# A change to a kernel

A Trainium2 kernel in raw Bass. Each change is traced through the code before it is run; then its result is given, and at the end why.

## The kernel

This version passes the check below. Parts that the changes do not touch are left out, as marked.

~~~python
from contextlib import ExitStack
import concourse.bass as bass
from concourse import mybir
ALU = mybir.AluOpType
ACT = mybir.ActivationFunctionType
AX = mybir.AxisListType
F32 = mybir.dt.float32
F32R = mybir.dt.float32r
I32 = mybir.dt.int32
P = 128
N = 2048
D = 256
H = 8
HD = D // H
F = 4 * D
# ... lines 16 to 19 left out
NB = N // P
DC = D // P
FC = F // P
GT = 512
GB = GT // P
NG = N // GT
HG = P // HD
PAIR = 2 * P
NPAIR = N // PAIR
CH = 1024
UCH = 2 * N // CH
# ... lines 31 to 39 left out
SCALAR_FULLS = (1, 3, 5, 6, 7)
PV_LAG = 2
SUM_LAG = PV_LAG + HG
DEN_STEP = 2
PR = 4
MR = 16
CR = HG
FR = 4
POOL_LOW = (1, 3)
VECTOR_LOW = tuple(f for f in range(FC) if f not in POOL_LOW)
def program(nc, x, adj, nodemask, h_target, ln1_scale, ln1_bias, Wq, bq, Wk, bk, Wv, bv, Wo, bo,
            ln2_scale, ln2_bias, W1, W2, out):
    with ExitStack() as ctx:
        def sb(name, shape, dt=F32):
            return ctx.enter_context(nc.sbuf_tensor(name, shape, dt))
        def sem(name):
            return ctx.enter_context(nc.semaphore(name))
# ... lines 57 to 63 stand in the diff
        prob = sb("prob", [P, PR, N])
        probT = sb("probT", [P, 2, NB, PAIR])
        mask = sb("mask", [P, 2, 2, N])
        cpart = sb("cpart", [P, CR, PAIR])
        csum = sb("csum", [P, 2, PAIR])
        cin0 = sb("cin0", [P, DC, GT])
# ... lines 70 to 75 stand in the diff
        minhalf = sb("minhalf", [P, MR])
        minrow = sb("minrow", [P, MR // 2])
        denrow = sb("denrow", [P, 2, 2, H])
        rden = sb("rden", [P, NB, H])
        half_neg = sb("half_neg", [P, GB])
        nmask_i = sb("nmask_i", [NB, P], I32)
        nmask_r = sb("nmask_r", [NB, P])
        bias_r = sb("bias_r", [5 * DC, P])
        bias_c = sb("bias_c", [P, 3 * DC])
        nmaskf = sb("nmaskf", [P, NB])
        kbias = sb("kbias", [P, DC])
        qbias_s = sb("qbias_s", [P, DC])
        stats = sb("stats", [P, GB, 6])
        mv = sb("mv", [P, 2, GB, 2])
        vareps = sb("vareps", [P, 2, GB])
        rstd = sb("rstd", [P, 2, GB])
        xs = [prob[:, 0:2, :].rearrange("p a (b d) -> p (a b) d", d=D), probT[:, 0, :, :]]
# ... lines 93 to 101 stand in the diff
        ofs += 3 * D
        head_sel = spare[0:H, ofs:ofs + D]
        ofs += D
        small_f = spare[:, ofs:NB * PAIR]
        rest_bm = [csum[:, :, :].rearrange("p r t -> p (r t)"), cin0[:, 0, :], cin0[:, 1, :],
                   cpart[:, 0:2, :].rearrange("p r t -> p (r t)")]
        bias_m = [[prob[:, 3, g * GT:(g + 1) * GT] for g in range(NG)], rest_bm]
        ring_hl = mask[:, 1, :, :].rearrange("p a n -> p (a n)").bitcast(F32R).rearrange(
            "p (r s n) -> p r s n", r=FR, s=2)
        kring = qst[:, :, :, :].rearrange("p b h t -> p (b h t)").rearrange("p (r s n) -> p r s n", r=FR, s=2)
        NS = 2 * NG
# ... lines 113 to 124 stand in the diff
        w1h = q1[:, 0, :]
        w1l, w2h, w2l = (kst[:, h, :] for h in range(3))
        W1L_HEAD, W2H_HEAD, W2L_HEAD = range(3)
        hidTh, hidTl = (k1[:, 3 * N + s * DC * GT:3 * N + (s + 1) * DC * GT].rearrange("p (c n) -> p c n", c=DC)
                        for s in range(2))
        gelh, gell = (k1[:, 4 * N + s * FC * GT:4 * N + (s + 1) * FC * GT].rearrange("p (c n) -> p c n", c=FC)
                      for s in range(2))
        rdT = q1[0:H, 1, :].rearrange("p (g s n) -> p g s n", g=2, s=2)
        w1h_c, w1l_c = (w.rearrange("p (c f) -> p c f", c=DC) for w in (w1h, w1l))
        w2h_c, w2l_c = (w.rearrange("p (c d) -> p c d", c=FC) for w in (w2h, w2l))
        gel = prob[:, 0:2, :].rearrange("p a (c n) -> p (a c) n", n=GT)
        cin_rest = probT[:, :, :, :].rearrange("p b s t -> p (b s t)")[:, 0:DC * GT].rearrange(
            "p (c n) -> p c n", c=DC)
        cins = [cin0[:], cin1[:], cin2[:], cin_rest]
        m1 = mask[:, 1, :, :].rearrange("p a n -> p (a n)")
        s2_bc = m1[:, 0:D]
        b2_bc = m1[:, D:2 * D]
        bo_bc = m1[:, 2 * D:3 * D]
        hid = m1[:, 1024:2048].rearrange("p (b d) -> p b d", d=D)
        xres = m1[:, 3072:4096].rearrange("p (b d) -> p b d", d=D)
        ht2 = vals[:, 0:2 * GB, :]
        wo = m1[:, 2048:2048 + DC * D].rearrange("p (c n) -> p c n", c=DC)
        score = [ctx.enter_context(nc.psum_tensor(f"score{i}", [P, CH], F32)) for i in range(2)]
        trA = ctx.enter_context(nc.psum_tensor("trA", [P, GT], F32))
        trB = ctx.enter_context(nc.psum_tensor("trB", [P, GT], F32))
        pv = ctx.enter_context(nc.psum_tensor("pv", [P, GT], F32))
        trC = ctx.enter_context(nc.psum_tensor("trC", [P, GT], F32))
        ring = (trA, trB, trC)
# ... lines 153 to 159 stand in the diff
        s_wb = sem("bias_rows_loaded")
        s_wqs = sem("query_weights_scaled")
        s_mbi = sem("mask_spread_loaded")
        s_mb = sem("masked_bias_ready")
        s_neg = sem("mean_negated")
        s_ident = sem("identity_ready")
        s_brow = sem("bias_columns_loaded")
        s_browT = sem("bias_columns_turned")
        s_rowsf = sem("mask_as_float")
        s_rowsT = sem("mask_and_biases_turned")
        s_xin = [sem(f"group_loaded{g}") for g in range(2 * NG)]
        s_adj0 = sem("adj_loaded0")
        s_adj1 = sem("adj_loaded1")
        s_psel = sem("part_selector_ready")
        s_biases = sem("biases_copied")
        s_zero = sem("constants_zeroed")
        s_const = sem("constants_ready")
        s_stat = sem("stats_taken")
        s_mv1 = sem("moments_x")
        s_mv2 = sem("moments")
        s_pc = sem("pool_small_step")
# ... lines 181 to 187 stand in the diff
        s_vp = sem("values_projected")
        s_hi = sem("high_part")
        s_lo = sem("low_part")
        s_ve = sem("values_copied")
        s_parts = [sem(f"parts_stored{r}") for r in range(FR + 2)]
        s_kst = [sem(f"keys_stacked{g}") for g in range(NG)]
        s_own = sem("keys_copied_in_own_quadrant")
        s_bo = sem("value_bias_projected")
        s_bo1 = sem("output_bias_added")
# ... lines 197 to 203 stand in the diff
        s_qk = sem("scores_ready")
        s_mx = sem("minimum_taken")
        s_nm = sem("minimum_of_row")
        s_exp = sem("exp_done")
        s_trD = sem("transposed_for_vector")
        s_trA = sem("transposed_for_scalar")
        s_evD = sem("copied_by_vector")
        s_evA = sem("copied_by_scalar")
        s_pv = sem("context_summed")
        s_ctx = sem("context_copied")
        s_sum = sem("parts_summed")
        s_sumc = sem("sums_copied")
        s_cst = [sem(f"context_stored{r}") for r in range(2)]
        s_den = sem("denominators")
        s_wol = sem("output_weights_loaded")
        s_w3 = sem("ln2_and_bias_loaded")
        s_w1l = sem("ffn_weights1_loaded")
# ... lines 221 to 233 left out
        s_h2 = sem("residual_added")
# ... lines 235 to 252 left out
        def rows(a, g):
            return a.rearrange("(b p) d -> p b d", p=P)[:, g * GB:(g + 1) * GB, :]
# ... lines 255 to 267 left out
                    out[ring_index(u, j)] = ("v" if j in VECTOR_FULLS else "s", len(who) * u + who.index(j) + 1)
            for v in range(NPAIR * H // HG):
                out[sum_index(v)] = ("sum", v + 1)
            return out
        FILLS = fills()
        IN_BODY = {"v": len(VECTOR_FULLS) * BU, "s": len(SCALAR_FULLS) * BU, "sum": BU // HG}
        def wait_emptied(eng, i, at):
            first = isinstance(i, int) and i == 0
            before = at - RING
            if first and before not in FILLS:
                before -= RING
            if before < 0:
                return
            who, n = FILLS[before]
            s = {"v": s_evD, "s": s_evA, "sum": s_sumc}[who]
            wait(eng, s, n if first else (i - 1) * IN_BODY[who] + n)
# ... lines 284 to 289 stand in the diff
        def sources_until(k):
            return sum(1 for j in SOURCES if j <= k)
        def targets_until(k):
            return k + 1 - sources_until(k)
        def tokens(k):
            return xs[k // NG][:, k % NG * GB:(k % NG + 1) * GB, :]
        def turned(k):
            return turned_ring[:, k % 2, :, :]
        def slice_of(k, c):
            return ((sources_until(k) if is_source(k) else targets_until(k)) - 1) * DC + c
        QUERY_SLOTS = (0, 1, 2, 3, 0, 1, 4, 5)
        def slot_of(k, c):
            return slice_of(k, c) % FR if is_source(k) else QUERY_SLOTS[slice_of(k, c)]
        def split_halves(k, c):
            r = slot_of(k, c)
            if r < FR:
# ... lines 306 to 323 left out
                        "(h d) n -> d h n", d=HD)).then_inc(s_qst[b], 16)
        @block.sync
        def _(sp):
            def load_rows(k):
                kind, g = STEPS[k]
                sp.dma_start(tokens(k), rows(x if kind == "s" else h_target, g)).then_inc(s_xin[k], 16)
            def load_weights(j, w, s):
                sp.dma_start(wqkv[:, j, :, :], w.rearrange("(c p) n -> p c n", p=P)).then_inc(s, 16)
            sp.dma_start(nmask_i[:], nodemask.rearrange("(b p) -> b p", p=P)).then_inc(s_rows, 16)
            load_rows(0)
            load_rows(1)
            for r, b in enumerate((bq, bk, ln1_bias, bv, ln1_scale)):
                sp.dma_start(bias_r[DC * r:DC * (r + 1), :], b.rearrange("(c p) -> c p", p=P)).then_inc(s_brow, 16)
            load_weights(0, Wq, s_wq)
            sp.dma_start(mask_i, nodemask.rearrange("(a n) -> a n", a=1).to_broadcast([P, N])
                         ).then_inc(s_mbi, 16)
# ... lines 340 to 346 stand in the diff
            for r, b in enumerate((bo, ln1_bias)):
                sp.dma_start(brow[:, r, :], b.rearrange("(a d) -> a d", a=1)).then_inc(s_wb, 16)
            load_adj(sp, 0, s_adj0)
            for k in range(NG + 1, len(STEPS)):
                load_rows(k)
            def stack_keys(k):
                g = STEPS[k][1]
                r = slice_of(k, 0) % FR
                sp.wait_ge(s_lo, DC * (k + 1))
                for turn in range(1, 4):
                    for hh in range(HG):
                        quad = (hh + turn) % 4
                        sp.dma_start(
                            kst[HD * quad:HD * (quad + 1), hh:H:HG, g * GT:(g + 1) * GT].bitcast(F32),
                            kring[HD * hh:HD * (hh + 1), r:r + DC, KEY_QUADRANTS[quad], :].bitcast(F32)
                        ).then_inc(s_kst[g], 16)
            def store_queries(k):
                g = STEPS[k][1]
                for c in range(DC):
                    sp.wait_ge(s_lo, DC * k + c + 1)
# ... lines 367 to 375 stand in the diff
            for g in range(0, NG, 2):
                sp.wait_ge(s_kst[g], 16 * 3 * HG)
            sp.wait_ge(s_own, HG * (NG - 1))
            for r, n in enumerate(stored_until(DC)):
# ... lines 380 to 389 stand in the diff
                sp.wait_ge(s_parts[r], 16 * n)
            for g in range(1, NG, 2):
                sp.wait_ge(s_kst[g], 16 * 3 * HG)
            sp.wait_ge(s_own, HG * NG)
            load_adj(sp, 1, s_adj1)
            load_queries(sp, 1, 1)
            def store(i, v):
                p, c = v // DC, v % DC
                pair = i * PAIRS_IN_BODY + p
                sp.wait_ge(s_sumc, i * (BU // HG) + v + 1)
                sp.nop(nofuse=True)
                sp.dma_start(ctx_scr[c * P:(c + 1) * P, bass.ds(pair * PAIR, PAIR)],
                             csum[:, v % 2, :]).then_inc(s_cst[v % 2], 16)
            def refill(i, p):
                pair = i * PAIRS_IN_BODY + p
                sp.wait_ge(s_mx, pair * PCH + PCH)
                sp.nop(nofuse=True)
                load_adj(sp, pair + 2, (s_adj0, s_adj1)[p])
                sp.wait_ge(s_qk, pair * PCH + PCH)
                sp.nop(nofuse=True)
                load_queries(sp, pair + 2, p)
            def load_context(g):
                sp.dma_start(cins[g], ctx_scr[:, g * GT:(g + 1) * GT].rearrange("(c p) n -> p c n", p=P)
                             ).then_inc(s_cin[g], 16)
            def load_ahead():
                sp.wait_ge(s_mx, (NPAIR - 1) * PCH)
                for j, (w, s) in enumerate(((W1, s_w1l), (W2, s_w2l))):
                    sp.dma_start(w12[:, j, :].rearrange("p (c f) -> p c f", f=w.shape[1]),
                                 w.rearrange("(c p) f -> p c f", p=P)).then_inc(s, 16)
                sp.wait_ge(s_cst[0], 16 * (NPAIR - 1))
# ... lines 420 to 426 stand in the diff
                        store(i, DC * p - 1)
                    store(i, DC * p)
                    if not last:
                        refill(i, p)
            body(0, True, False)
            with sp.Fori(1, TRIPS - 1) as i:
                body(i, False, False)
            i = TRIPS - 1
            store(i, -1)
            store(i, 0)
            load_ahead()
            store(i, 1)
            store(i, 2)
            sp.wait_ge(s_mx, NPAIR * PCH)
            sp.dma_start(wo, Wo.rearrange("(c p) n -> p c n", p=P)).then_inc(s_wol, 16)
            sp.wait_ge(s_bst, 16)
            for dst, v in ((s2_bc, ln2_scale), (b2_bc, ln2_bias), (bo_bc, bias_scr)):
                sp.dma_start(dst, v.rearrange("(a d) -> a d", a=1).to_broadcast([P, D])).then_inc(s_w3, 16)
            store(TRIPS, -1)
            for r in range(2):
                sp.wait_ge(s_cst[r], 16 * (NPAIR * DC // 2))
            load_context(NG - 1)
            for g in range(NG):
                if g >= 1:
                    sp.wait_ge(s_out, 16 * g)
# ... lines 452 to 458 stand in the diff
            for j in range(GB):
                sp.wait_ge(s_y2, GB * (NG - 1) + j + 1)
                sp.dma_start(rows(out, NG - 1)[:, j, :], xres[:, j, :]).then_inc(s_out, 16)
            sp.wait_ge(s_out, 16 * (NG - 1 + GB))
        @block.gpsimd
        def _(pool):
            pool.memset(ident[:], 0.0).then_inc(s_zero, 1)
            pool.memset(head_sel, 0.0).then_inc(s_zero, 1)
            pool.memset(half_neg[:], -0.5).then_inc(s_const, 1)
            pool.wait_ge(s_zero, 1)
            pool.affine_select(out=ident[:], in_=ident[:], compare_op=ALU.not_equal, fill=1.0, base=0,
                               pattern=[[-1, P]], channel_multiplier=1).then_inc(s_ident, 1)
            pool.wait_ge(s_rows, 16)
            pool.tensor_scalar(nmask_r[:], nmask_i[:], 1.0, None, ALU.is_equal).then_inc(s_rowsf, 1)
            pool.wait_ge(s_zero, 2)
            pool.affine_select(out=head_sel.rearrange("h (g d) -> h g d", d=HD),
# ... lines 475 to 480 left out
            def small(ins):
                step[0] += 1
                ins.then_inc(s_pc, 1)
                pool.wait_ge(s_pc, step[0])
            def root(k):
                g = STEPS[k][1]
                pool.wait_ge(s_mv2, GB * (k + 1))
                if is_source(k):
                    pool.wait_ge(s_mv1, GB * sources_until(k))
                    small(pool.tensor_scalar(eps_x[:, k, :], mv_x[:, k, :, 1], EPS, EPS, ALU.add, ALU.mult))
                    small(pool.tensor_tensor(var_h[:, k, :], mv_h[:, k, :, 1], eps_x[:, k, :], ALU.add))
                else:
                    small(pool.tensor_scalar(var_h[:, k, :], mv_h[:, k, :, 1], EPS, None, ALU.add))
                small(pool.tensor_tensor(root_h[:, k, :], var_h[:, k, :], half_neg[:], ALU.pow))
                if k == 0:
                    pool.wait_ge(s_rowsT, 2)
# ... lines 497 to 509 stand in the diff
                pool.wait_ge(s, count)
                pool.nop(nofuse=True)
                pool.tensor_scalar(a, a.bitcast(I32), 0.0, NEG, ALU.is_equal, ALU.mult).then_inc(s_m, 1)
            WPIECES, SPLITS, SPLIT_FROM = 8, 3, 4
            def split_weights(j, low, k):
                w = N // WPIECES
                at = slice(k * w, (k + 1) * w)
                hi, lo = ((w1h, w1l), (w2h, w2l))[j]
                s, loaded = ((s_w1s, s_w1l), (s_w2s, s_w2l))[j]
                done = (NPAIR - 1) * PCH
                if not low:
                    if k == 0:
                        pool.wait_ge(loaded, 16)
                        pool.wait_ge(s_qk, done + (j and UCH * (W2H_HEAD + 1)))
                    pool.tensor_copy(hi[:, at], w12[:, j, at]).then_inc(s, 1)
                else:
                    if k == 0:
                        pool.wait_ge(s_qk, done + UCH * ((W1L_HEAD, W2L_HEAD)[j] + 1))
                        pool.wait_ge(s, WPIECES)
                    pool.tensor_tensor(lo[:, at], w12[:, j, at], hi[:, at].bitcast(F32), ALU.subtract).then_inc(s, 1)
            def stack_own(k, roots):
                g = STEPS[k][1]
                r = slice_of(k, 0) % FR
                pool.wait_ge(s_lo, DC * (k + 1))
                pool.wait_ge(s_r2, roots)
                for hh in range(HG):
                    at = slice(HD * hh, HD * (hh + 1))
                    pool.tensor_copy(kst[at, hh:H:HG, g * GT:(g + 1) * GT],
                                     kring[at, r:r + DC, KEY_QUADRANTS[hh], :]).then_inc(s_own, 1)
                pool.wait_ge(s_own, HG * (g + 1))
            for k in range(len(STEPS)):
# ... lines 541 to 551 stand in the diff
                    pp = (p - 1) % 2
                    fresh = not (last and p == 1)
                    pool.wait_ge(s_mx, i * BCH + 2 * t + 2)
                    if t >= MR // 2 or not (isinstance(i, int) and i == 0):
                        pool.wait_ge(s_exp, i * (BCH // 2) + t - MR // 2 + 1)
                    pool.nop(nofuse=True)
                    pool.tensor_scalar(minrow[:, t % (MR // 2):t % (MR // 2) + 1],
                                       minhalf[:, 2 * t % MR:2 * t % MR + 1],
                                       minhalf[:, (2 * t + 1) % MR:(2 * t + 1) % MR + 1], None,
                                       ALU.min).then_inc(s_nm, 1)
                    if fresh and 5 <= j < 5 + PIECES // 2:
                        load = 16 * (i + 2) if p == 1 else 16 * (i + 1)
                        for k in (2 * (j - 5), 2 * (j - 5) + 1):
                            convert(pp, k, (s_adj0, s_adj1)[pp], load)
                    if last and p == 1 and j >= SPLIT_FROM:
                        for n in range(SPLITS * (j - SPLIT_FROM), SPLITS * (j - SPLIT_FROM + 1)):
                            if n < 4 * WPIECES:
                                split_weights(n // (2 * WPIECES), n // WPIECES % 2, n % WPIECES)
            body(0, False)
# ... lines 571 to 576 stand in the diff
                small3(pool.tensor_scalar(vareps[:, b, :], mv[:, b, :, 1], EPS, None, ALU.add))
                if g >= 2:
                    pool.wait_ge(s_n2, GB * (g - 1))
                pool.tensor_tensor(rstd[:, b, :], vareps[:, b, :], half_neg[:], ALU.pow).then_inc(s_r3, 1)
            step3 = [0]
            def small3(ins):
                step3[0] += 1
                ins.then_inc(s_p3, 1)
                pool.wait_ge(s_p3, step3[0])
            def add_x(g):
                for j in range(GB):
                    pool.wait_ge(s_y1, GB * g + j + 1)
                    pool.wait_ge(s_xr, 16 * (g + 1))
                    pool.tensor_tensor(xres[:, j, :], xres[:, j, :], ht2[:, g % 2 * GB + j, :], ALU.add).then_inc(s_y2, 1)
            def gelu_low(g):
                for f in POOL_LOW:
                    pool.wait_ge(s_g, 2 * (FC * g + f + 1))
# ... lines 594 to 603 stand in the diff
            act.wait_ge(s_browT, 1)
            act.activation(qbias_s[:], bank[6][:, 0:DC], ACT.Copy, scale=QSCALE).then_inc(s_biases, 1)
            act.activation(kbias[:], bank[6][:, DC:2 * DC], ACT.Copy).then_inc(s_biases, 1)
            act.activation(bias_c[:], bank[6][:, 2 * DC:5 * DC], ACT.Copy).then_inc(s_biases, 1)
            def relu(k):
                n = sources_until(k)
                act.wait_ge(s_neg, n - 1)
                for j in range(GB):
                    t = tokens(k)[:, j, :]
                    act.activation(t, t, ACT.Relu, bias=nmean_x[:, k, j:j + 1]).then_inc(s_relu, 1)
            def normalise(k):
                act.wait_ge(s_r2, k + 1)
                for j in range(GB):
                    t = tokens(k)[:, j, :]
                    act.activation(t, t, ACT.Identity, bias=nbias_h[:, k, j:j + 1],
                                   scale=rstd_h[:, k, j:j + 1]).then_inc(s_xn, 1)
            def high(k, c):
                act.wait_ge(s_prj, DC * k + c + 1)
# ... lines 622 to 629 left out
            def copy_values(k, half):
                at = STEPS[k][1] * GB + 2 * half
                act.wait_ge(s_vp, 2 * (sources_until(k) - 1) + half + 1)
                act.activation(vals[:, at:at + 2, :], bank[4 + half].rearrange("p (b d) -> p b d", d=D),
# ... lines 634 to 636 left out
            act.activation(wqkv[:, 0, :, :], wqkv[:, 0, :, :], ACT.Copy, scale=QSCALE).then_inc(s_wqs, 1)
            normalise(1)
            relu(2)
            for k in range(len(STEPS)):
                high(k, 0)
                high(k, 1)
                if k in SOURCES:
# ... lines 644 to 646 left out
                if k == LAST_SOURCE:
                    normalise(k + 2)
                if is_source(k):
                    copy_values(k, 0)
                    copy_values(k, 1)
                if k == LAST_SOURCE:
                    normalise(k + 3)
            def exps(i, t):
                p, c, h = t // (ROWS * H), t % ROWS, t // ROWS % H
                wait(act, s_nm, i * (BCH // 2) + t + 1)
                if t % (ROWS * H) == 0:
                    wait(act, s_den, i * PAIRS_IN_BODY + p - 1)
                a = prob[:, (t + PR // 2) % PR, :]
                act.activation(a, a, ACT.Exp, bias=minrow[:, t % (MR // 2):t % (MR // 2) + 1], scale=-1.0,
                               accum_out=denrow[:, p % 2, c, h:h + 1]).then_inc(s_exp, 1)
            def copy_full(i, u, j):
                at = SCALAR_FULLS.index(j)
# ... lines 664 to 670 stand in the diff
                wait(act, s_trA, (i * BU + u) * len(SCALAR_FULLS) + at + 1)
                c, b = j // 4, j % 4 * 4
                act.activation(
                    probT[:, u % 2, b:b + 4, c * P:(c + 1) * P],
                    ring[ring_index(u, j) % RING][:].rearrange("p (s t) -> p s t", t=P), ACT.Copy).then_inc(s_evA, 1)
            def copy_context(i, u):
                wait(act, s_pv, i * BU + u + 1)
                if u % HG == 0:
                    wait(act, s_sum, i * (BU // HG) + u // HG)
                act.activation(cpart[:, u % CR, :], pv[:, 0:PAIR], ACT.Copy).then_inc(s_ctx, 1)
            def step(i, w, first, over):
                def due(lag):
                    return not (first and w < lag) and not (over and w >= lag)
                if due(1):
                    exps(i, ROWS * (w - 1) + 1)
                    copy_full(i, w - 1, 3)
                if due(0):
# ... lines 688 to 708 left out
            def mask3(g):
                for j in range(GB):
# ... lines 711 to 713 left out
                    act.activation(ht2[:, g % 2 * GB + j, :], hid[:, j, :], ACT.Copy,
                                   scale=nmaskf[:, g * GB + j:g * GB + j + 1]).then_inc(s_n3, 1)
# ... lines 716 to 739 left out
        def _(dve):
            count = [0]
            def moments(k, src_stats, dst, s_dst):
                for j in range(GB):
                    dve.bn_stats(src_stats[:, j, :], tokens(k)[:, j, :]).then_inc(s_stat, 1)
# ... lines 745 to 748 left out
            def moments_x(k):
# ... lines 750 to 753 left out
                moments(k, stats_x, mv_x, s_mv1)
                dve.wait_ge(s_mv1, GB * n)
                if k == SOURCES[0]:
                    for j in range(GB):
                        t = tokens(k)[:, j, :]
                        dve.tensor_scalar(t, t, mv_x[:, k, j, 0:1], 0.0, ALU.subtract, ALU.max).then_inc(s_relu, 1)
                else:
                    dve.tensor_scalar(nmean_x[:, k, :], mv_x[:, k, :, 0], -1.0, None, ALU.mult).then_inc(s_neg, 1)
            def moments_h(k):
# ... lines 763 to 768 left out
                moments(k, stats_h, mv_h, s_mv2)
            def masked_bias(g):
# ... lines 771 to 773 left out
                for c in reversed(range(DC)):
                    dve.tensor_scalar(bias_m[c][g], mask_i[:, g * GT:(g + 1) * GT], 1.0, bias_c[:, c:c + 1],
                                      ALU.is_equal, ALU.mult).then_inc(s_mb, 1)
            def shift(k):
                g = STEPS[k][1]
                dve.wait_ge(s_mb, DC * (g + 1))
                for c in range(DC):
                    dve.wait_ge(s_tp, DC * k + c + 1)
# ... lines 782 to 784 left out
                    dve.scalar_tensor_tensor(turned(k)[:, c, :], bank[c], bias_c[:, 2 * DC + c:2 * DC + c + 1],
                                             bias_m[c][g], ALU.mult, ALU.add).then_inc(s_tc, 1)
            def low(k):
                for c in range(DC):
                    dve.wait_ge(s_hi, DC * k + c + 1)
                    halves = split_halves(k, c)
                    dve.scalar_tensor_tensor(halves[:, 1, :], projection(k, c),
                                             (kbias if is_source(k) else qbias_s)[:, c:c + 1],
                                             halves[:, 0, :].bitcast(F32), ALU.add, ALU.subtract).then_inc(s_lo, 1)
            def output_bias():
                dve.wait_ge(s_wb, 48)
                dve.wait_ge(s_bo, 1)
                dve.tensor_tensor(brow[:, 2, :], bank[4][0:1, 0:D], brow[:, 0, :], ALU.add).then_inc(s_bo1, 1)
                dve.wait_ge(s_bo1, 1)
                dve.tensor_tensor(brow[:, 2, :], brow[:, 2, :], brow[:, 1, :], ALU.add).then_inc(s_bo2, 1)
            dve.wait_ge(s_rowsT, 1)
            dve.tensor_copy(nmaskf[:], bank[7][:, 0:NB]).then_inc(s_rowsT, 1)
# ... lines 802 to 828 left out
            dve.wait_ge(s_const, 2)
            dve.tensor_copy(head_sel_r[:], head_sel).then_inc(s_hsel, 1)
            dve.tensor_reduce(part_sel[:], ident[:].rearrange("p (j d) -> p d j", d=HD), AX.X,
                              ALU.add).then_inc(s_psel, 1)
            dve.wait_ge(s_adj0, 16)
            m0 = mask[:, 0, :, :].rearrange("p a n -> p (a n)")
            dve.tensor_scalar(m0, m0.bitcast(I32), 0.0, NEG, ALU.is_equal, ALU.mult).then_inc(s_m0, 1)
            shift(5)
            shift(6)
            low(5)
            shift(7)
            low(6)
            low(7)
            dve.wait_ge(s_prj, DC * len(STEPS))
            def copy_full(i, u, j):
                at = VECTOR_FULLS.index(j)
# ... lines 845 to 851 stand in the diff
                wait(dve, s_trD, (i * BU + u) * len(VECTOR_FULLS) + at + 1)
                c, b = j // 4, j % 4 * 4
                dve.tensor_copy(
                    probT[:, u % 2, b:b + 4, c * P:(c + 1) * P],
                    ring[ring_index(u, j) % RING][:].rearrange("p (s t) -> p s t", t=P)).then_inc(s_evD, 1)
            def masked_min(i, n):
                t, half = n // 2, n % 2
                p, c = n // PCH, (n % UCH) // 2
                if n % PCH == 0:
                    if isinstance(i, int) and i == 0 and n == 0:
                        dve.wait_ge(s_m0, 1)
# ... lines 863 to 869 stand in the diff
                dve.tensor_tensor_reduce(
                    out=prob[:, (t + PR // 2) % PR, half * CH:(half + 1) * CH], in0=score[n % 2][:],
                    in1=mask[:, p % 2, c, half * CH:(half + 1) * CH], scale=1.0, scalar=HUGE,
                    op0=ALU.add, op1=ALU.min, accum_out=minhalf[:, n % MR:n % MR + 1]).then_inc(s_mx, 1)
            def copy_sum(i, v):
                wait(dve, s_sum, i * (BU // HG) + v + 1)
                wait(dve, s_cst[v % 2], 16 * (i * (BU // HG // 2) + v // 2))
                dve.tensor_copy(csum[:, v % 2, :], ring[sum_index(v) % RING][:, 0:PAIR]).then_inc(s_sumc, 1)
            def denominators(i, p):
                pair = i * PAIRS_IN_BODY + p
                wait(dve, s_exp, (pair + 1) * ROWS * H)
                d = denrow[:, p % 2, :, :].rearrange("p b h -> p (b h)")
                o = rden[:].rearrange("p b h -> p (b h)")[:, bass.ds(pair * 2 * H, 2 * H)]
                dve.reciprocal(o, d).then_inc(s_den, 1)
            def step(i, w, first, over):
                def due(lag):
# ... lines 886 to 909 left out
            def rden_low(g):
                dve.wait_ge(s_rtc, g + 1)
                b = g if g < 2 else 4 + g
                dve.tensor_tensor(rdT[:, g % 2, 1, :], bank[b][0:H, :], rdT[:, g % 2, 0, :].bitcast(F32),
                                  ALU.subtract).then_inc(s_rtl, 1)
            def normalise(g):
                dve.wait_ge(s_cin[g], 16)
                for c in range(DC):
                    dve.wait_ge(s_rb, DC * g + c + 1)
                    dve.tensor_tensor(cins[g][:, c, :], bank[2 + c], cins[g][:, c, :],
                                      ALU.mult).then_inc(s_cn, 1)
            def middle(g):
                for j in range(GB):
                    dve.wait_ge(s_wo, GB * g + 2 * (j // 2) + 2)
                    if g == 0 and j == 0:
                        dve.wait_ge(s_w3, 16 * 3)
                    if g >= 1:
                        dve.wait_ge(s_n3, GB * g)
                    dve.tensor_tensor(hid[:, j, :], bank[j // 2][:, D * (j % 2):D * (j % 2) + D], bo_bc,
                                      ALU.add).then_inc(s_h1, 1)
                gelu_low(g - 1, 0)
                gelu_low(g - 1, 1)
# ... lines 932 to 940 stand in the diff
                for j in range(GB):
                    dve.wait_ge(s_h2, GB * g + j + 1)
                    if g >= 1:
                        dve.wait_ge(s_mv3, GB * g)
                    dve.bn_stats(stats[:, j, :], hid[:, j, :]).then_inc(s_st3, 1)
                gelu_low(g - 1, 4)
                for j in range(GB):
                    dve.wait_ge(s_st3, GB * g + j + 1)
                    dve.bn_aggr(mv[:, b, j, :], stats[:, j, :]).then_inc(s_mv3, 1)
                gelu_low(g - 1, 5)
                gelu_low(g - 1, 6)
                gelu_low(g - 1, 7)
                if g == 0:
                    normalise(1)
                dve.wait_ge(s_mv3, GB * (g + 1))
                for j in range(GB):
                    dve.scalar_tensor_tensor(hid[:, j, :], hid[:, j, :], mv[:, b, j, 0:1], s2_bc,
                                             ALU.subtract, ALU.mult).then_inc(s_n1, 1)
# ... lines 959 to 961 left out
                for j in range(GB):
                    dve.wait_ge(s_n1, GB * g + j + 1)
                    dve.scalar_tensor_tensor(hid[:, j, :], hid[:, j, :], rstd[:, b, j:j + 1], b2_bc,
                                             ALU.mult, ALU.add).then_inc(s_n2, 1)
            def back(g, j):
                if g >= 0:
                    dve.wait_ge(s_f2, GB * g + j + 1)
                    r = ht2[:, g % 2 * GB + j, :]
                    dve.tensor_tensor(r, bank[6 + j % 2][:, 0:D], r, ALU.add).then_inc(s_y1, 1)
            def hidden_low(g):
                for c in range(DC):
                    dve.wait_ge(s_c3, DC * g + c + 1)
                    dve.tensor_tensor(hidTl[:, c, :], bank[2 + c], hidTh[:, c, :].bitcast(F32),
                                      ALU.subtract).then_inc(s_c3l, 1)
            def gelu_low(g, f):
                if g >= 0 and f not in POOL_LOW:
                    dve.wait_ge(s_g, 2 * (FC * g + f + 1))
                    dve.tensor_tensor(gell[:, f, :], gel[:, f, :],
                                      gelh[:, f, :].bitcast(F32), ALU.subtract).then_inc(s_gl, 1)
# ... lines 981 to 1006 left out
        def _(pe):
# ... lines 1008 to 1012 left out
            def turn(k):
                for c in range(DC):
                    wait(pe, s_tc, DC * (k - 1) + c + 1)
                    for j in range(GB):
                        if c == 0:
                            pe.wait_ge(s_xn, GB * k + j + 1)
                        mm = pe.transpose(bank[c][:, j * P:(j + 1) * P], tokens(k)[:, j, c * P:(c + 1) * P],
                                          ident[:])
                    mm.then_inc(s_tp, 1)
            def project(k, m):
                w = wqkv[:, 1 if is_source(k) else 0, :, :]
                if k == 0:
                    pe.wait_ge(s_wqs, 1)
                if k == SOURCES[0]:
# ... lines 1027 to 1035 left out
            def project_values(k, half):
# ... lines 1037 to 1040 left out
                if k == SOURCES[1] and half == 0:
                    pe.wait_ge(s_bo1, 1)
                for j in (2 * half, 2 * half + 1):
                    for c in range(DC):
                        mm = pe.matmul(bank[4 + half][:, j % 2 * D:(j % 2 + 1) * D],
                                       turned(k)[:, c, j * P:(j + 1) * P],
                                       wqkv[:, 2, c, :], start=(c == 0), stop=(c == DC - 1))
                mm.then_inc(s_vp, 1)
            def output_bias():
                pe.wait_ge(s_wb, 48)
                pe.wait_ge(s_ve, 1)
                for c in range(DC):
                    mm = pe.matmul(bank[4][0:1, 0:D], bias_c[:, DC + c:DC + c + 1], wo_early[:, c, :],
# ... lines 1054 to 1064 left out
            for k in SOURCES[1:]:
                project(k, 0)
                project(k, 1)
                if k == SOURCES[1]:
# ... lines 1069 to 1089 left out
            def turn_probs(i, u, j):
                mine, who = (s_trD, VECTOR_FULLS) if j in VECTOR_FULLS else (s_trA, SCALAR_FULLS)
                t = ROWS * u + j // 4
                if isinstance(i, int) and i == 0 and u == 0 and j == 0:
                    pe.wait_ge(s_lo, len(STEPS) * DC)
# ... lines 1095 to 1157 left out
            pe.wait_ge(s_tc, len(STEPS) * DC)
            pe.wait_ge(s_lo, (len(STEPS) - 1) * DC)
# ... lines 1160 to 1184 left out
            def project_out(g):
# ... lines 1186 to 1191 left out
                for j in range(GB):
                    for c in range(DC):
                        mm = pe.matmul(bank[j // 2][:, D * (j % 2):D * (j % 2) + D],
# ... lines 1195 to 1228 left out
            def ffn2(g, js):
# ... lines 1230 to 1233 left out
                for j in js:
                    if GB * g + j >= 2:
                        pe.wait_ge(s_y1, GB * g + j - 1)
                    for f in range(FC):
# ... lines 1238 to 1243 left out
                        mm = split_products(bank[6 + j % 2][:, 0:D],
# ... lines 1245 to 1285 left out
def kernel(**inputs):
# ... lines 1287 to 1291 left out
    for name in _INS:
        a = np.ascontiguousarray(inputs[name])
        arrays[f"in_{name}"] = a
        args.append(nc.dram_tensor(f"in_{name}", a.shape, mybir.dt.from_np(a.dtype), kind="ExternalInput").ap())
    out = nc.dram_tensor("out_0", (N, D), F32, kind="ExternalOutput").ap()
# ... lines 1297 to 1299 left out
~~~

## The check

Each version is built for the chip and then run in the instruction-level simulator with its race detector on. The run must end, and the outputs must be finite and agree with the reference within bounds. A version can fail by a data race, a semaphore race, a deadlock, NaN or inf, wrong values, a read of memory that it has not written, or a refusal by the build. The simulator fills memory that was never written with NaN and refuses most reads of bytes that still belong to an earlier tile.

## Change 1, to the kernel above

~~~diff
--- before.py
+++ after.py
@@ -57,7 +57,6 @@
         parts_scr = nc.dram_tensor("parts_scr", (2, D, N), F32).ap()
         bias_scr = nc.dram_tensor("bias_scr", (D,), F32).ap()
         ctx_scr = nc.dram_tensor("ctx_scr", (D, N), F32).ap()
-        ht_scr = nc.dram_tensor("ht_scr", (N, D), F32).ap()
         kst = sb("kst", [P, H, N], F32R)
         qst = sb("qst", [P, 2, H, PAIR], F32R)
         vals = sb("vals", [P, NB, D])
@@ -70,6 +69,9 @@
         cin1 = sb("cin1", [P, DC, GT])
         cin2 = sb("cin2", [P, DC, GT])
         htin = sb("htin", [P, GB, D])
+        s1_row = sb("s1_row", [P, D])
+        mv_t = sb("mv_t", [P, 2 * NG, GB, 2])
+        rstd_t = sb("rstd_t", [P, 2 * NG, GB])
         ident = sb("ident", [P, P])
         part_sel = sb("part_sel", [P, HD])
         head_sel_r = sb("head_sel_r", [H, D], F32R)
@@ -93,9 +95,8 @@
         turned_ring = prob[:, 2, :].rearrange("p (r c n) -> p r c n", r=2, c=DC)
         mask_i = prob[:, 3, :].bitcast(I32)
         spare = probT[:, 1, :, :].rearrange("p b t -> p (b t)")
-        s1_bc = spare[:, 0:D]
-        wqkv = spare[:, D:D + 3 * DC * D].rearrange("p (w c n) -> p w c n", w=3, c=DC)
-        ofs = D + 3 * DC * D
+        wqkv = spare[:, 0:3 * DC * D].rearrange("p (w c n) -> p w c n", w=3, c=DC)
+        ofs = 3 * DC * D
         wo_early = spare[:, ofs:ofs + DC * D].rearrange("p (c n) -> p c n", c=DC)
         ofs += DC * D
         brow = spare[0:1, ofs:ofs + 3 * D].rearrange("p (r n) -> p r n", r=3)
@@ -113,12 +114,12 @@
         stats_x = small_f[:, 0:6 * GB].rearrange("p (b s) -> p b s", s=6)
         stats_h = small_f[:, 6 * GB:12 * GB].rearrange("p (b s) -> p b s", s=6)
         ofs = 12 * GB
-        mv_x, mv_h = (small_f[:, ofs + a * NS * GB * 2:ofs + (a + 1) * NS * GB * 2].rearrange(
-            "p (k b s) -> p k b s", k=NS, s=2) for a in range(2))
-        ofs += 4 * NS * GB
-        eps_x, var_h, root_h, rstd_h, mean_r, nbias_h, nmean_x = (
+        mv_x = small_f[:, ofs:ofs + NS * GB * 2].rearrange("p (k b s) -> p k b s", k=NS, s=2)
+        ofs += 2 * NS * GB
+        eps_x, var_h, root_h, mean_r, nbias_h, nmean_x = (
             small_f[:, ofs + a * NS * GB:ofs + (a + 1) * NS * GB].rearrange("p (k b) -> p k b", k=NS)
-            for a in range(7))
+            for a in range(6))
+        mv_h, rstd_h = mv_t[:, :, :, :], rstd_t[:, :, :]
         w12 = mask[:, 0, :, :]
         k1 = kst[:, :, :].rearrange("p h n -> p (h n)")
         q1 = qst[:, :, :, :].rearrange("p b h t -> p b (h t)")
@@ -153,7 +154,7 @@
         bank = [score[0][:, 0:GT], score[0][:, GT:CH], score[1][:, 0:GT], score[1][:, GT:CH],
                 trA[:, :], trB[:, :], pv[:, :], trC[:, :]]
         s_rows = sem("mask_and_biases_loaded")
-        s_w1 = sem("ln1_loaded")
+        s_w1 = sem("ln1_scale_loaded")
         s_wq = sem("query_weights_loaded")
         s_wk = sem("key_weights_loaded")
         s_wv = sem("value_weights_loaded")
@@ -181,7 +182,7 @@
         s_r2 = sem("rstd_ready")
         s_relu = sem("relu_done")
         s_xn = sem("normalised")
-        s_sc = sem("scaled")
+        s_res = sem("residual_scaled")
         s_tp = sem("rows_transposed")
         s_tc = sem("transposes_shifted")
         s_prj = sem("projected")
@@ -197,7 +198,6 @@
         s_bo2 = sem("output_bias_ready")
         s_bst = sem("output_bias_stored")
         s_qst = [sem(f"queries_stacked{b}") for b in range(2)]
-        s_hts = sem("targets_stored")
         s_htin = sem("targets_loaded")
         s_m0 = sem("first_mask_ready")
         s_m = sem("mask_ready")
@@ -284,6 +284,7 @@
         block = ctx.enter_context(nc.Block())
         STEPS = [("t", 0)] + [("s", g) for g in range(NG)] + [("t", g) for g in range(1, NG)]
         SOURCES = [k for k, (kind, _) in enumerate(STEPS) if kind == "s"]
+        TARGETS = [k for k, (kind, _) in enumerate(STEPS) if kind == "t"]
         LAST_SOURCE = SOURCES[-1]
         def is_source(k):
             return STEPS[k][0] == "s"
@@ -340,7 +341,6 @@
             load_rows(2)
             load_weights(1, Wk, s_wk)
             load_weights(2, Wv, s_wv)
-            sp.dma_start(s1_bc, ln1_scale.rearrange("(a d) -> a d", a=1).to_broadcast([P, D])).then_inc(s_w1, 16)
             load_rows(3)
             load_rows(4)
             sp.dma_start(wo_early, Wo.rearrange("(c p) n -> p c n", p=P)).then_inc(s_wb, 16)
@@ -367,9 +367,6 @@
                     sp.dma_start(
                         parts_scr[:, c * P:(c + 1) * P, g * GT:(g + 1) * GT].rearrange("s p n -> p s n"),
                         split_halves(k, c).bitcast(F32)).then_inc(s_parts[slot_of(k, c)], 16)
-            def store_target(k):
-                sp.wait_ge(s_sc, GB * targets_until(k))
-                sp.dma_start(rows(ht_scr, STEPS[k][1]), tokens(k)).then_inc(s_hts, 16)
             store_queries(0)
             for k in SOURCES[:-1]:
                 stack_keys(k)
@@ -380,10 +377,8 @@
                 wait(sp, s_parts[r], 16 * n)
             load_queries(sp, 0, 0)
             stack_keys(LAST_SOURCE)
-            store_target(0)
             for k in range(LAST_SOURCE + 1, len(STEPS)):
                 store_queries(k)
-                store_target(k)
             sp.wait_ge(s_bo2, 1)
             sp.dma_start(bias_scr.rearrange("(a d) -> a d", a=1), brow[:, 2, :]).then_inc(s_bst, 16)
             for r, n in enumerate(stored_until(DC * NG)):
@@ -420,7 +415,9 @@
                 sp.wait_ge(s_cst[1], 16 * (NPAIR - 2))
                 for g in range(NG - 1):
                     load_context(g)
-                sp.dma_start(htin[:], rows(ht_scr, 0)).then_inc(s_htin, 16)
+                sp.dma_start(s1_row[:], ln1_scale.rearrange("(a d) -> a d", a=1).to_broadcast([P, D])
+                             ).then_inc(s_w1, 16)
+                sp.dma_start(htin[:], rows(h_target, 0)).then_inc(s_htin, 16)
             def body(i, first, last):
                 for p in range(PAIRS_IN_BODY):
                     if not (first and p == 0):
@@ -452,7 +449,7 @@
                 sp.dma_start(xres, rows(x, g)).then_inc(s_xr, 16)
                 if g + 1 < NG:
                     sp.wait_ge(s_h2, GB * (g + 1))
-                    sp.dma_start(htin[:], rows(ht_scr, g + 1)).then_inc(s_htin, 16)
+                    sp.dma_start(htin[:], rows(h_target, g + 1)).then_inc(s_htin, 16)
                 if g + 1 < NG:
                     sp.wait_ge(s_y2, GB * (g + 1))
                     sp.dma_start(rows(out, g), xres).then_inc(s_out, 16)
@@ -497,13 +494,13 @@
                 small(pool.tensor_tensor(rstd_h[:, k, :], root_h[:, k, :], nmaskf[:, g * GB:(g + 1) * GB], ALU.mult))
                 small(pool.tensor_tensor(mean_r[:, k, :], mv_h[:, k, :, 0], rstd_h[:, k, :], ALU.mult))
                 pool.tensor_scalar(nbias_h[:, k, :], mean_r[:, k, :], -1.0, None, ALU.mult).then_inc(s_r2, 1)
-            def scale(k):
-                if k == 0:
-                    pool.wait_ge(s_w1, 16)
-                pool.wait_ge(s_tp, DC * (k + 1))
-                for j in range(GB):
-                    t = tokens(k)[:, j, :]
-                    pool.tensor_tensor(t, t, s1_bc, ALU.mult).then_inc(s_sc, 1)
+            def residual(g):
+                k = TARGETS[g]
+                pool.wait_ge(s_w1, 16)
+                pool.wait_ge(s_htin, 16 * (g + 1))
+                for j in range(GB):
+                    pool.scalar_tensor_tensor(htin[:, j, :], htin[:, j, :], mv_h[:, k, j, 0:1], s1_row[:],
+                                              ALU.subtract, ALU.mult).then_inc(s_res, 1)
             def convert(b, k, s, count):
                 w = 2 * N // PIECES
                 a = mask[:, b, :, :].rearrange("p a n -> p (a n)")[:, k * w:(k + 1) * w]
@@ -541,11 +538,7 @@
                 root(k)
                 if k - 1 in SOURCES[:-1]:
                     stack_own(k - 1, k + 1)
-                if k == SOURCES[1]:
-                    scale(0)
             stack_own(LAST_SOURCE, len(STEPS))
-            for k in range(LAST_SOURCE + 1, len(STEPS)):
-                scale(k)
             def body(i, last):
                 for t in range(BCH // 2):
                     p, j = t // (PCH // 2), t % (PCH // 2)
@@ -571,6 +564,7 @@
             for i in range(1, TRIPS - 1):
                 body(i, False)
             body(TRIPS - 1, True)
+            residual(0)
             def norm3(g):
                 b = g % 2
                 pool.wait_ge(s_mv3, GB * (g + 1))
@@ -594,10 +588,13 @@
                     pool.tensor_tensor(gell[:, f, :], gel[:, f, :], gelh[:, f, :].bitcast(F32),
                                        ALU.subtract).then_inc(s_glp, 1)
             norm3(0)
+            residual(1)
             for g in range(NG):
                 gelu_low(g)
                 if g + 1 < NG:
                     norm3(g + 1)
+                if g + 2 < NG:
+                    residual(g + 2)
                 add_x(g)
         @block.scalar
         def _(act):
@@ -664,7 +661,6 @@
                 if isinstance(i, int) and i == 0 and u == 1 and at == 0:
                     act.wait_ge(s_bst, 16)
                 if isinstance(i, int) and i == 0 and u == 0 and at == 0:
-                    act.wait_ge(s_hts, 16 * NG)
                     act.wait_ge(s_tp, DC * len(STEPS))
                 if at == 0:
                     wait(act, s_pv, i * BU + u - 1)
@@ -845,7 +841,6 @@
                 if isinstance(i, int) and i == 0 and u == 1 and at == 0:
                     dve.wait_ge(s_bst, 16)
                 if isinstance(i, int) and i == 0 and u == 0 and at == 0:
-                    dve.wait_ge(s_hts, 16 * NG)
                     dve.wait_ge(s_tp, DC * len(STEPS))
                 if at == 0:
                     wait(dve, s_pv, i * BU + u - 1)
@@ -863,7 +858,6 @@
                     else:
                         dve.wait_ge(s_m, 16 * (i * PAIRS_IN_BODY + n // PCH))
                 if isinstance(i, int) and i == 0 and n == PR:
-                    dve.wait_ge(s_hts, 16 * NG)
                     dve.wait_ge(s_tp, DC * len(STEPS))
                 dve.wait_ge(s_qk, i * BCH + n + 1)
                 dve.nop(nofuse=True)
@@ -932,9 +926,9 @@
                 for j in range(GB):
                     dve.wait_ge(s_h1, GB * g + j + 1)
                     tb = g * GB + j
-                    dve.wait_ge(s_htin, 16 * (g + 1))
-                    dve.scalar_tensor_tensor(hid[:, j, :], hid[:, j, :], nmaskf[:, tb:tb + 1], htin[:, j, :],
-                                             ALU.mult, ALU.add).then_inc(s_h2, 1)
+                    dve.wait_ge(s_res, tb + 1)
+                    dve.scalar_tensor_tensor(hid[:, j, :], htin[:, j, :], rstd_h[:, TARGETS[g], j:j + 1],
+                                             hid[:, j, :], ALU.mult, ALU.add).then_inc(s_h2, 1)
                 gelu_low(g - 1, 2)
                 gelu_low(g - 1, 3)
                 b = g % 2
~~~

### Trace

1. The hunks in diff order.
- `ht_scr` is dropped. SBUF tensors `s1_row`, `mv_t` and `rstd_t` are added.
- `s1_bc` leaves `spare`, so `wqkv` and every later `ofs` move down by D. `mv_h` and `rstd_h` become views of `mv_t` and `rstd_t`.
- `s_sc` becomes `s_res`, `s_hts` goes, and `TARGETS` appears.
- On sync, the early ln1_scale load and `store_target` go. `load_ahead` loads `s1_row`, then `htin` straight from `h_target`, and the tail loop reloads `htin` from `h_target`.
- On gpsimd, `scale(k)` gives way to `residual(g)`, called after the bodies, after `norm3(0)`, and inside the tail loop before `add_x(g)`.
- On scalar and vector, three `s_hts` waits go.
- On vector, `middle` now waits `s_res` and computes `htin * rstd_h + hid`.

2. Space. The big tensors are kst 65536, qst 16384, vals 16384, and prob, probT and mask 32768 each, giving 196608 bytes. Adding cpart 4096, csum 2048, cin0..2 12288 and htin 4096 gives 219136. ident, part_sel and head_sel_r add 1664, and the small ones about 2616, for 223416. The additions are 1024 + 256 + 128 = 1408, giving 224824 against 229376 physical. The old total already exceeds 208 KiB, so the full 16 KiB of scratch is not charged against this kernel. At most about 4.5 KB remain, which likely leaves room for padding.

3. Do the `spare` views still fit? wqkv takes 0..1536, wo_early to 2048, brow to 2816 and head_sel to 3072. small_f is 3072..4096, or 1024 floats. Its use is 48 + 2·8·4 = 112, then 6·32 = 192, ending at 304. `for a in range(6)` matches six names. The views are disjoint.

4. Do the bytes behind `mv_h` and `rstd_h` survive to the tail? They lie in their own tensors, and `moments_h` and `root` write them for each k. STEPS is t0, s0..s3, t1..t3, so TARGETS = [0, 5, 6, 7]. `mv_h[:, k, j, 0:1]` is the mean of the h_target row. The pool waited on `s_mv2` in `root`, so its own reads follow the vector writes. `rstd_h` was written under `small`, which waits on completion. Every `s_res` increment comes later on that engine, so the vector's read is ordered too.

5. Is the arithmetic the same? Before, `hid*nmask + (h*rstd*mask - mean*rstd*mask)*s1`. Now, `((h-mean)*s1)*rstd_h + hid`, with `rstd_h = root*nmask`. On an unmasked row these agree. On a masked row `hid` keeps the attention result instead of becoming 0. LN2 works per row, and `mask3` multiplies by `nmaskf` into `ht2`, giving 0 either way. `back` and `add_x` use `ht2`. The lines that turn rows for the FFN are left out, so its input is not seen.

6. Is the new instruction legal? `pool.scalar_tensor_tensor` has two SBUF tensors, a [P,1] SBUF pointer and an SBUF output, with no PSUM. The Trainium skill forbids GpSimd only PSUM here and does not say whether this opcode has a Pool form. A small doubt remains.

7. What did the removed `s_hts` waits cover? They covered the stores of `tokens(k)` out of prob and probT half 0. Those stores no longer exist. The remaining reader is the PE transpose, covered by `act.wait_ge(s_tp, DC * len(STEPS))` and its vector twins. The pool's in-place `scale` of those tokens is gone. small_f in probT half 1 is last used in `root(7)`, which feeds `s_r2`, then `normalise(7)`, `s_xn`, and the last `s_tp`. That chain also closes it.

8. Can `htin` race? A DMA fills it, the pool rewrites it after `pool.wait_ge(s_htin, 16 * (g + 1))`, and the vector reads it after `dve.wait_ge(s_res, tb + 1)`. The reload follows `sp.wait_ge(s_h2, GB * (g + 1))`. Only one load is in flight per semaphore, so the full count means landed data, as the DMA page of the Trainium skill requires. `s1_row` has its own `s_w1`.

9. Does the new pool order close with the sync order? The printed sync tail for trip g is: wait `s_out` 16g (g ≥ 1), load `xres`, wait `s_h2` 4(g+1), load `htin` for g+1, wait `s_y2` 4(g+1), store out. The `htin` counts are therefore:
- 16 from `load_ahead`, group 0
- 32 in trip g=0, group 1
- 48 in trip g=1, group 2
- 64 in trip g=2, group 3

The pool runs residual(0) (needs 16), norm3(0), residual(1) (needs 32), then trip g=0: gelu_low(0), norm3(1), residual(2), add_x(0).

10. Early calls. residual(0) needs `s_htin` 16 and `s_w1` 16, both from `load_ahead`, whose waits depend on loop work only. It gives `s_res` 4. The vector's `middle(0)` then gives `s_h2` 4. Sync in trip 0 issues group 1, so `s_htin` reaches 32 and residual(1) passes with `s_res` 8. Nothing blocks yet.

11. residual(2) in pool trip 0 waits `s_htin` ≥ 48. The increment from 32 to 48 comes from sync trip g=1. To reach it, sync must pass the end of trip 0: `sp.wait_ge(s_y2, GB * (g + 1))`, that is `s_y2` ≥ 4. The pool raises `s_y2` in `add_x(0)`, by `.then_inc(s_y2, 1)`, and `add_x(0)` stands after `residual(g + 2)` in the same in-order stream. Can another path supply the value? `s_y2` counts GB per group, exactly `add_x`'s four instructions. The tail wait `GB * (NG - 1) + j + 1` agrees, so another incrementer would break the count. No other `htin` load is printed.

12. The cycle is thus pool residual(2) → `s_htin` 48 → sync trip 1 → `s_y2` 4 → pool add_x(0) → behind residual(2). In the old code the vector waited on `s_htin`, in `middle`, and the pool never did, so add_x(0) could proceed. `middle(1)` can finish, since `s_res` is 8, but `s_h2` 8 does not help: sync stands at `s_y2` before it gets to that wait. Moving the `htin` wait onto the pool made the cycle, on every schedule.

13. Weighing. Space, views, statistics and the lifetime of `htin` close. The Pool form of the opcode and the unseen FFN input are small doubts. The hold in the first tail trip is certain from printed lines and comes before any final output is compared. The forecast is a deadlock between gpsimd at `s_htin` ≥ 48 and sync at `s_y2` ≥ 4.

Verdict before the run: it deadlocks (chance of passing: 3 in 100).

### Result

The version was refused by the build.

~~~text
ValueError: I-1380: Engine Pool is invalid for TensorScalarPtr instruction. Must be DVE. A scalar_tensor_tensor runs only on the Vector engine (DVE), and the compiler refuses the program. Use nc.vector.scalar_tensor_tensor
  line 1291, in kernel: program(nc, *args, out)
  line 460, in program: @block.gpsimd
  line 567, in _: residual(0)
  line 502, in residual: pool.scalar_tensor_tensor(htin[:, j, :], htin[:, j, :], mv_h[:, k, j, 0:1], s1_row[:],
~~~

## Trying a fix

I-1380 refuses `pool.scalar_tensor_tensor` in `residual`, first reached by `residual(0)`: that form runs only on the Vector engine. The change introduced it, and step 6 left it as a small doubt. Pool already runs `tensor_scalar` with a [P,1] operand for `minrow`, and `tensor_tensor`, so subtract and multiply can be split there. The multiply reads the subtract's output, so a completion wait must stand between them; a separate semaphore keeps `s_res` at one per row block. The refusal hides the hold of steps 11 and 12: `residual(2)` waits `s_htin` 48, which sync issues only after `s_y2` 4 from `add_x(0)`, queued behind it. `add_x(g)` must come first. Moving the work to vector would lengthen its stream and abandon the Pool preparation.

~~~diff
--- before.py
+++ after.py
@@ -184,4 +184,5 @@
         s_xn = sem("normalised")
         s_res = sem("residual_scaled")
+        s_cen = sem("residual_centred")
         s_tp = sem("rows_transposed")
         s_tc = sem("transposes_shifted")
@@ -500,6 +501,9 @@
                 pool.wait_ge(s_htin, 16 * (g + 1))
                 for j in range(GB):
-                    pool.scalar_tensor_tensor(htin[:, j, :], htin[:, j, :], mv_h[:, k, j, 0:1], s1_row[:],
-                                              ALU.subtract, ALU.mult).then_inc(s_res, 1)
+                    pool.tensor_scalar(htin[:, j, :], htin[:, j, :], mv_h[:, k, j, 0:1], None,
+                                       ALU.subtract).then_inc(s_cen, 1)
+                for j in range(GB):
+                    pool.wait_ge(s_cen, GB * g + j + 1)
+                    pool.tensor_tensor(htin[:, j, :], htin[:, j, :], s1_row[:], ALU.mult).then_inc(s_res, 1)
             def convert(b, k, s, count):
                 w = 2 * N // PIECES
@@ -594,7 +598,7 @@
                 if g + 1 < NG:
                     norm3(g + 1)
+                add_x(g)
                 if g + 2 < NG:
                     residual(g + 2)
-                add_x(g)
         @block.scalar
         def _(act):
~~~

Both Pool forms already occur in the passing kernel. `s_cen` reaches GB(g+1) and `s_res` keeps its counts; the added semaphore replaces the removed `s_hts`. After `add_x(0)`, sync can store group 0 and load `htin` for group 2, since `middle(1)` has already raised `s_h2` to 8. The old vector wait on `s_htin` needed the same order. Remaining risks are SBUF padding and whether the left-out FFN lines read masked `ht2`, which is likely. Chance of passing: 86 in 100.

The patched version passed the check.

The run confirms that the build accepts the split and that the program ends with right values; the patched version was not run on a chip. The patch cures the refusal for the check and gives up only the fused instruction and the early place of `residual(g + 2)`. The swap was not tested alone, so the hold stays a deduction. The forecast's FFN remark guesses at left-out lines. No other printed Pool line has the form.

## Why change 1 failed

The deciding rule comes from the build's message: a fused `scalar_tensor_tensor` belongs to the Vector engine alone, whatever its shapes and memories. Before the change every printed use stood under `dve`, and the old `scale` on Pool used a plain `tensor_tensor`. The second rule, for the hold that no run reached, is program order: an engine must not wait for a value whose supply needs a later instruction in its own stream. Formerly no printed Pool line waited on `s_htin`.

On a chip. The build refuses this version, so no program exists and nothing reaches a chip.

The trace in hindsight. Step 6 looked at the right line and ranked it below a hold, although a refusal precedes every run. In the printed passing code `scalar_tensor_tensor` stands only under `dve`, in `shift`, `low` and `middle`, while Pool uses `tensor_scalar`, `tensor_tensor`, `tensor_copy`, `memset` and `affine_select`. That contrast marked an untried pair of engine and opcode.

Steps 9 to 12 recount correctly, but no run reached that second fault; the patched version does not have it. The space sum in step 2 and the row algebra in step 5 also hold. Step 7 is inexact where it says that small_f is last used in `root(7)`: `nbias_h` lies in small_f and the scalar engine's `normalise` still reads it. The chain that step 7 names, through `s_xn` to the last `s_tp`, covers that read too, so its conclusion stands.

To carry over. When a change moves arithmetic to another engine, check first that the exact instruction form is allowed there; a `scalar_tensor_tensor` issued from Pool is refused by the build before any wait matters. An opcode that the passing code issues on one engine only deserves more than a small doubt. When a wait moves with the arithmetic, check also that nothing later in the new engine's stream has to run before it can pass.
